# Stack of graph convolution layers over an edge list, with anchor attention

A Trainium2 kernel in raw Bass, and a series of changes to it. Each change is traced through the code, then its result is given.

Node features are held in SBUF as 50 blocks of 128 rows (`X`, `H`, `O`, `T`, `A`), and the edges as 832 tiles taken four to a group. In `sum_pass` the Pool queue gathers source rows into four `G` buffers, the vector engine builds one-hot windows in `S`, the tensor engine multiplies them into two PSUM banks, and the vector engine adds the banks into `A`. In `block_loop` a block is staged in one of two `in_st` slots by the scalar or vector engine, transposed by the tensor engine, copied to `tT` by the scalar engine, multiplied by weights and evacuated by the vector engine, in the hop loops by the scalar engine as well. Every engine runs its own instruction stream, and only semaphore counts order one against another; `ch` makes the vector engine wait for its own instruction. `rest_pass` runs only where `rest_i` says that a group reaches past two blocks of destinations.

## The inputs

The reference program's inputs, by name, type and shape:

~~~text
x: float32 [6250, 128]
src: int32 [106250]
dst: int32 [106250]
edge_type_8: int32 [106250]
L0_gnn_Wl1: float32 [128, 128]
L0_gnn_bl1: float32 [128]
L0_gnn_Wr1: float32 [128, 128]
L0_gnn_gamma: float32 [128]
L0_gnn_beta: float32 [128]
L0_gnn_Wl2: float32 [128, 128]
L0_gnn_bl2: float32 [128]
L0_gnn_Wr2: float32 [128, 128]
L1_gnn_bases: float32 [2, 4, 128, 128]
L1_gnn_comp: float32 [2, 9, 4]
L1_gnn_root: float32 [2, 128, 128]
L1_gnn_bias: float32 [2, 128]
L2_gnn_W1: float32 [128, 128]
L2_gnn_b1: float32 [128]
L2_gnn_W2: float32 [128, 128]
L2_gnn_b2: float32 [128]
L2_gnn_gamma: float32 [128]
L2_gnn_beta: float32 [128]
L3_gnn_node_anchor: float32 [5, 128]
L3_gnn_attn_w: float32 [5, 128]
L3_gnn_attn_b: float32 [5]
L3_gnn_edge_anchor: float32 [5, 128]
L3_gnn_edge_w: float32 [5, 256]
L3_gnn_edge_b: float32 [5]
~~~

## The kernel

This version passes the check below. Parts that the changes do not touch are left out, as marked.

~~~python
import concourse.bass as bass
from concourse import mybir
from concourse.alu_op_type import AluOpType as ALU
from contextlib import ExitStack
FP = mybir.dt.float32
I32 = mybir.dt.int32
BF = mybir.dt.bfloat16
ACT = mybir.ActivationFunctionType
AX = mybir.AxisListType
P = 128
N = 6250
E = 106250
NB = 50
NPAD = NB * P
PAD_NODE = 49 * P - 1
TILES = 832
CHUNKS = 7
COLS = CHUNKS * P
GT = 4
GROUPS = TILES // GT
LOOK = GROUPS + 1
WINDOWS = NB // 2
ITERS = GROUPS // 4
R = 8
A5 = 5
PARTS = 3
B5 = PARTS * A5
DR = PARTS * R
D5 = 16
AW = P + R
NCHANNELS = float(P)
LAST = N - 48 * P
EPS = 1e-5
L2_EPS = 1e-12
CREDIT = 4
WEIGHT_LOADS = 25
NORM_DVE = 30
UB = 5
UW = UB * 2 * A5
def gnn_stack(nc, x, src, dst, edge_type, Wl1, bl1, Wr1, gamma0, beta0, Wl2, bl2, Wr2,
# ... lines 41 to 43 left out
    with ctx:
        def sb(name, cols, dt=FP, parts=P):
            return ctx.enter_context(nc.sbuf_tensor(name, [parts, cols], dt))
        def sem(name):
            return ctx.enter_context(nc.semaphore(name))
        def dram(name, shape, dt=FP):
            return nc.dram_tensor(name, shape, dt, kind="Internal").ap()
# ... lines 51 to 56 left out
        X = sb("X", NB * P)
        H = sb("H", NB * P)
        O = sb("O", NB * P)
        T = sb("T", NB * P)
        A = sb("A", NB * AW)
# ... lines 62 to 65 left out
        AF = A3[:, :, 0:P]
# ... lines 67 to 89 left out
        G = [sb(f"G{g}", GT * AW) for g in range(4)]
        G3 = [t[:, :].rearrange("p (j f) -> p j f", f=AW) for t in G]
        S = sb("S", 2 * GT * 2 * P)
# ... lines 93 to 99 left out
        WT = sb("WT", 4 * P)
        PRJ = sb("PRJ", P)
# ... lines 102 to 128 left out
        tmp_i = A[:, 1400 + COLS:1400 + 2 * COLS].bitcast(I32)
        src_f = A[:, 1400 + 2 * COLS:1400 + 3 * COLS]
        dst_f = A[:, 1400 + 3 * COLS:1400 + 4 * COLS]
        tmp_f = A[:, 1400 + 4 * COLS:1400 + 5 * COLS]
        row_stats = T[:, 0:NB * 6]
        even_mean, even_var, odd_mean, odd_var = (row_stats.rearrange("p (b s) -> p b s", s=6)[:, :, i] for i in (1, 2, 4, 5))
        mean, total, diff, neg_mean = (T[:, 320 + i * NB:320 + (i + 1) * NB] for i in range(4))
        mix = [T[:, 2048 + i * P:2048 + (i + 1) * P] for i in range(R + 1)]
        xw_out = [T[:, i * R * P:(i + 1) * R * P] for i in range(2)]
        cnt_i, cnt_d = (T[:, 2048 + i * NB * R:2048 + (i + 1) * NB * R].bitcast(I32) for i in range(2))
        oht = [[T[:, (2 * s + h) * GT * P // 2:(2 * s + h + 1) * GT * P // 2].bitcast(BF) for h in range(2)] for s in range(2)]
        ohe = [T[:, 4096 + s * GT * R:4096 + (s + 1) * GT * R].rearrange("p (j r) -> p j r", r=R) for s in range(2)]
        wsel = [T[:, 4224 + s * GT * PARTS * R:4224 + (s + 1) * GT * PARTS * R] for s in range(2)]
        rest_sel = wsel[0][:, 0:GT * R].rearrange("p (j r) -> p j r", r=R)
        L16 = 4 * GT
        S_l3 = T[:, 0:L16 * P].bitcast(BF).rearrange("p (j d) -> p j d", d=2 * P)
        PRo = T[:, 4096:4096 + NB * 15].rearrange("p (b a) -> p b a", a=15)
        PT = T[:, 4900:4900 + NB * R].rearrange("p (b a) -> p b a", a=R)
        U = S[:, 0:NB * 2 * A5]
# ... lines 148 to 154 left out
        Q = A[:, 5260:5260 + NB * A5]
# ... lines 156 to 165 left out
        psum = ctx.enter_context(nc.psum_tensor("psum", [P, 8 * 512], FP))
# ... lines 167 to 181 left out
        w_c = sem("w_c")
        prep_done = sem("prep_done")
        to_root = sem("to_root")
        rooted = sem("rooted")
        h_ready = sem("h_ready")
        h_first = sem("h_first")
        h_act = sem("h_act")
        row_stats_in = sem("row_stats_in")
        scales_ready = sem("scales_ready")
        residual = sem("residual")
        centred = sem("centred")
        squared = sem("squared")
        digits_ready = sem("digits_ready")
        mixed = sem("mixed")
        anchors_clear = sem("anchors_clear")
        anchors_in = sem("anchors_in")
        table_in = sem("table_in")
        to_sum = sem("to_sum")
        summed = sem("summed")
# ... lines 201 to 259 left out
        BY_DVE, BY_ACT = (SAGE1, SAGE2, GIN, PROJ), (SAGE1, SAGE2, HOP1, HOP2, ANCHOR)
        steps_of = lambda i: NB // UB if i == ANCHOR else NB
        NORM_ACT_STEPS = (NB - NORM_DVE) // 5
        MIX_STEPS = 15
        staged_d_before = lambda i: NB * sum(l < i for l in BY_DVE)
        staged_a_before = lambda i: NB * sum(l < i for l in BY_ACT)
        def in_pairs(eng, body, blocks=NB):
            for b in range(4):
                body(b, b % 2, b // 2)
            with eng.Fori(1, (blocks - 2) // 4) as it:
                for j in range(4):
                    body(it * 4 + j, j % 2, it * 2 + j // 2)
            for b in (blocks - 2, blocks - 1):
                body(b, b % 2, b // 2)
        def is_block(b, *these):
            return isinstance(b, int) and b in these
        class Chain:
            def __init__(self, eng, sem):
                self.eng, self.sem, self.n = eng, sem, 0
            def __call__(self, ins):
                self.n += 1
                ins.then_inc(self.sem, 1)
                self.eng.wait_ge(self.sem, self.n)
        def width_in(i):
            return 2 * P if i in (SAGE1, SAGE2) else P
        REST_SAGE1, REST_SAGE2, REST_WT, REST_HOP1, REST_HOP2, REST_GIN, REST_L3 = range(7)
        rest_sums_before = lambda z: {REST_SAGE1: 0, REST_SAGE2: 1, REST_HOP1: 2, REST_HOP2: 3, REST_GIN: 4, REST_L3: 5}[z]
        def if_rest(eng):
            return eng.If(eng.value_load(rest_i[0:1, 0:1], min_val=0, max_val=1) > 0)
        @block.sync
        def _(sp):
# ... lines 291 to 294 left out
            for a, arr in enumerate((src, dst, edge_type)):
                sp.dma_start(raw3[a][:, 0:6, :], arr[0:full].rearrange("(c t p) -> t c p", p=P, c=6)).then_inc(edges_in, 16)
                sp.dma_start(raw3[a][0:whole, 6, :], arr[full:full + whole * P].rearrange("(t p) -> t p", p=P)).then_inc(edges_in, 16)
                sp.dma_start(raw3[a][whole:whole + 1, 6, 0:rest], arr[full + whole * P:E].rearrange("(o p) -> o p", o=1)).then_inc(edges_in, 16)
            sp.dma_start(X3[:, 0:48, :], x[0:48 * P, :].rearrange("(b p) f -> p b f", p=P)).then_inc(x_in, 16)
            sp.dma_start(X3[0:LAST, 48, :], x[48 * P:N, :]).then_inc(x_in, 16)
            loads = [(w_raw[:, i, :], w) for i, w in enumerate((Wl1, Wr1, Wl2, Wr2))]
            loads += [(w_raw[0:A5, 4, :], attn_w), (w_raw[A5:2 * A5, 4, :], edge_w[:, 0:P]),
# ... lines 303 to 323 left out
            def store_h(first, last):
                in_table = h_table.rearrange("(b p) f -> p b f", p=P)
                sp.dma_start(in_table[:, first:last, :], H3[:, first:last, :]).then_inc(table_in, 16)
            def store_normed(v, norm, first):
                sp.wait_ge(h_first, first)
                store_h(0, NORM_DVE // 2)
                sp.wait_ge(h_ready, v)
                store_h(NORM_DVE // 2, NORM_DVE)
                sp.wait_ge(h_act, NORM_ACT_STEPS * norm)
# ... lines 333 to 335 left out
            store_h(0, NB // 2)
            sp.wait_ge(h_ready, 2)
            store_h(NB // 2, NB)
            sp.wait_ge(dst_out, 16)
# ... lines 340 to 369 left out
            sp.wait_ge(evac_d, half + 2)
            sp.dma_start(out[0:NB // 2 * P, :].rearrange("(b p) f -> p b f", p=P), X3[:, 0:NB // 2, :]).then_inc(stored, 16)
            sp.wait_ge(evac_d, NB * ANCHOR + NB // UB + 2)
            sp.dma_start(out[NB // 2 * P:48 * P, :].rearrange("(b p) f -> p b f", p=P), X3[:, NB // 2:48, :]).then_inc(stored, 16)
# ... lines 374 to 376 left out
        def _(pool):
# ... lines 378 to 381 left out
            def gather(to, table, idx, done):
                nc.gpsimd.indirect_dma_start(out=to, out_offset=None, in_=table,
                                             in_offset=bass.IndirectOffsetOnAxis(ap=idx, axis=0)).then_inc(done, 16)
# ... lines 385 to 391 left out
            def gather_rest(z, *tables):
                with if_rest(pool):
                    if z in (REST_WT, REST_L3):
                        pool.wait_ge(rest_table_in, 16 if z == REST_WT else 32)
                    with pool.Fori(0, GROUPS) as k:
                        pool.wait_ge(rest_staged, (k + 1) * len(tables) + z * GROUPS)
                        pool.sem_inc(pool_turn, 1)
                        for i, (t, w) in enumerate(tables):
# ... lines 400 to 446 left out
        def _(act):
            def sqrt(to, of, v):
                act.wait_ge(to_root, v)
                nc.scalar.activation(to, of, ACT.Sqrt).then_inc(rooted, 1)
            def stage_pass(q, idx, more=None):
                with act.Fori(0, ITERS) as it:
                    for g in range(4):
# ... lines 454 to 458 left out
            def one_hot_rows(q, it, g, to, used, used_at, meanwhile=None):
# ... lines 460 to 462 left out
                nc.scalar.activation(to[0], dst_b[g % 2][:, :], ACT.Abs, bias=neg_row[0][:, bass.ds(k, 1)])
                nc.scalar.activation(to[1], dst_b[g % 2][:, :], ACT.Abs, bias=neg_row[1][:, bass.ds(k, 1)]).then_inc(oht_abs, 1)
                if meanwhile:
                    meanwhile()
                act.wait_ge(oht_abs, q * GROUPS + k + 3)
                nc.scalar.activation(to[0], to[0], ACT.Relu, bias=1.0, scale=-1.0)
                nc.scalar.activation(to[1], to[1], ACT.Relu, bias=1.0, scale=-1.0).then_inc(oht_ready, 1)
            def block_loop(i, stage_block=None, late=None):
                w = width_in(i)
                parts = UW if i == ANCHOR else P
                steps = steps_of(i)
                def body(b, s, pair):
                    n = NB * i + b
                    if stage_block and is_block(b, 0):
                        act.wait_ge(transposed, n + 2)
                        stage_block(b, s).then_inc(staged_a, 1)
                    if stage_block and not is_block(b, steps - 1):
                        act.wait_ge(transposed, n + 2)
                        stage_block(b + 1, 1 - s).then_inc(staged_a, 1)
                    act.wait_ge(transposed, n + 3)
                    if i != GIN:
                        act.wait_ge(multiplied, n + 1)
                    elif not is_block(b, 0, 1):
                        act.wait_ge(hidden, b - 1)
                    cols = P if i == ANCHOR else w
                    nc.scalar.activation(tT[s][0:parts, 0:cols], bank[6 + s][0:parts, 0:cols], ACT.Copy).then_inc(t_copied, 1)
                    if late and not is_block(b, 0):
                        late(b - 1, 1 - s, pair - 1 + s)
                in_pairs(act, body, steps)
                if late:
                    late(NB - 1, 1, NB // 2 - 1)
            def normalise(norm):
                act.wait_ge(scales_ready, norm)
                with act.Fori(0, NORM_ACT_STEPS) as it:
                    for j in range(5):
                        b = it * 5 + NORM_DVE + j
# ... lines 499 to 501 left out
            def squares(norm):
                for half in range(2):
                    act.wait_ge(centred, 2 * (norm - 1) + half + 1)
                    at = slice(half * NB // 2, (half + 1) * NB // 2)
                    nc.scalar.activation(H3[:, at, :], T3[:, at, :], ACT.Square).then_inc(squared, 1)
            def stage_h(cols):
                return lambda b, s: nc.scalar.activation(in_st[s][:, cols], H[:, bass.ds(b * P, P)], ACT.Copy)
# ... lines 509 to 526 left out
            sqrt(sd[:, :], var[:, :], 3)
            act.wait_ge(h_ready, 2)
            stage_pass(1, src_i, lambda it, g: one_hot_rows(0, it, g, oht[g % 2], looked_up, it * 4 + g + 1))
            block_loop(SAGE2, stage_h(slice(P, 2 * P)))
# ... lines 531 to 533 left out
            for l in range(2):
                def evacuate(m, s, pair):
# ... lines 536 to 538 left out
                    nc.scalar.activation(xw_out[s][:, 4 * P:8 * P], bank[3 + 2 * s][:, :], ACT.Copy).then_inc(evac_a, 1)
                act.wait_ge(h_ready, 3 + l)
                act.wait_ge(h_act, NORM_ACT_STEPS * 2)
                block_loop(HOP1 + l, stage_h(slice(0, P)), evacuate)
                stage_pass(2 + l, xw_i)
            sqrt(stat2[:, :], stat[:, :], 6)
            normalise(3)
            act.wait_ge(h_ready, 5)
            stage_pass(4, src_i)
            def relu_hidden(m, s, pair):
                act.wait_ge(hidden, m + 1)
                act.wait_ge(multiplied, NB * GIN + m + 1)
                nc.scalar.activation(zT[s][:, :], bank[4 + s][:, 0:P], ACT.Relu, bias=b1c[:, :]).then_inc(hidden_c, 1)
# ... lines 552 to 555 left out
            normalise(4)
            act.wait_ge(h_ready, 6)
            block_loop(PROJ)
            act.wait_ge(soft_in, 1)
            nc.scalar.activation(n5[0], n5[0], ACT.Exp).then_inc(soft_exp, 1)
            def stage_16(it, u):
                act.wait_ge(logits_done, it + 1)
                nc.scalar.activation(stage16[u][:, :], src_i[:, bass.ds(it * L16, L16)], ACT.Copy).then_inc(idx16, 1)
            def rows_ahead(it, u, g):
                lo = lo_l3[u][:, g * GT:(g + 1) * GT, :]
                def source_distances():
                    act.wait_ge(scattered, 4 if isinstance(it, int) else it * 4 + g - 3)
                    for j in range(GT):
                        last = nc.scalar.activation(lo[:, j, :], iota[:, 0:P], ACT.Abs,
# ... lines 570 to 573 left out
                if g < 2:
                    act.wait_ge(lo_abs, it * 2 + g + 1)
                    nc.scalar.activation(lo, lo, ACT.Relu, bias=1.0, scale=-1.0).then_inc(lo_ready, 1)
            stage_16(0, 0)
            stage_16(1, 1)
# ... lines 579 to 625 left out
            def first_blocks(k, groups):
                return nc.values_load_multi_w_load_instructions(
                    blk_i[0:1, bass.ds(k, groups)], engines=[mybir.EngineType.PE], min_val=0, max_val=NB - 2)[1]
            def sum_pass(q, cols, more=None):
                with pe.Fori(0, ITERS) as it:
                    at = first_blocks(it * 4, 4) if more else None
                    for g in range(4):
                        k = it * 4 + g
                        if more:
                            more(k, g, at[g])
                        pe.wait_ge(windows_ready, LOOK * q + k + 1)
                        pe.wait_ge(gathered[g], 64 * (ITERS * q + it + 1))
                        pe.wait_ge(sums_added, LOOK * q + k + 1)
                        for h in range(2):
                            for j in range(GT):
                                last = nc.tensor.matmul(bank[g % 2][:, h * AW:h * AW + cols],
                                                        S3[g % 2][:, j, h * P:(h + 1) * P], G3[g][:, j, 0:cols],
                                                        start=(j == 0), stop=(j == GT - 1))
                        last.then_inc(windows_summed, 1)
            def rest_pass(z, cols):
                with if_rest(pe):
                    with pe.Fori(0, GROUPS) as k:
                        pe.wait_ge(rest_gathered[z], 16 * GT * (k + 1))
                        pe.sem_inc(pe_turn, 1)
                        with pe.Fori(0, WINDOWS) as w:
                            pe.wait_ge(rest_windows, (k + rest_sums_before(z) * GROUPS) * WINDOWS + w + 1)
                            for h in range(2):
                                for j in range(GT):
                                    last = nc.tensor.matmul(bank[0][:, h * AW:h * AW + cols], S3[0][:, j, h * P:(h + 1) * P],
                                                            G3[0][:, j, 0:cols], start=(j == 0), stop=(j == GT - 1))
                            last.then_inc(rest_summed, 1)
# ... lines 657 to 665 left out
            def block_loop(i, products, first=None):
                w = width_in(i)
                lag = 2 if first else 1
                def body(b, s, pair):
                    n = NB * i + b
                    if i in BY_DVE:
                        pe.wait_ge(staged_d, staged_d_before(i) + b + 1)
                    if i in BY_ACT:
                        pe.wait_ge(staged_a, staged_a_before(i) + b + 1)
                    pe.wait_ge(t_copied, n + 1)
                    if w == 2 * P:
                        nc.tensor.transpose(bank[6 + s][:, 0:P], in_st[s][:, 0:P], ident[:, :])
                        last = nc.tensor.transpose(bank[6 + s][:, P:2 * P], in_st[s][:, P:2 * P], ident[:, :])
                    else:
                        last = nc.tensor.transpose(bank[6 + s][0:w, 0:P], in_st[s][:, 0:w], ident[:, :])
                    last.then_inc(transposed, 1)
                    if first and not is_block(b, 0):
                        early(b - 1, 1 - s)
                    if not is_block(b, *range(lag)):
                        product(b - lag, (s + lag) % 2)
                def early(m, s):
                    pe.wait_ge(t_copied, NB * i + m + 3)
                    first(m, s)
                def product(m, s):
                    if not first:
                        pe.wait_ge(t_copied, NB * i + m + 3)
                    pe.wait_ge(evac_d, NB * i + m + 1)
                    products(m, s).then_inc(multiplied, 1)
                in_pairs(pe, body, steps_of(i))
                if first:
                    early(NB - 1, 1)
                for m in range(steps_of(i) - lag, steps_of(i)):
                    product(m, m % 2)
            def sage(wl, wr):
                def products(m, s):
                    nc.tensor.matmul(bank[2 + s][:, 0:P], tT[s][:, 0:P], WT[:, wl * P:(wl + 1) * P], start=True, stop=False)
                    return nc.tensor.matmul(bank[2 + s][:, 0:P], tT[s][:, P:2 * P], WT[:, wr * P:(wr + 1) * P], start=False, stop=True)
# ... lines 703 to 711 left out
            def gin_hidden(m, s):
                if not is_block(m, 0, 1):
                    pe.wait_ge(hidden_c, m - 1)
                nc.tensor.matmul(bank[4 + s][:, 0:P], W1s[:, :], tT[s][:, 0:P], start=True, stop=True).then_inc(hidden, 1)
            def gin(m, s):
                pe.wait_ge(hidden_c, m + 1)
                return nc.tensor.matmul(bank[2 + s][:, 0:P], zT[s][:, :], W2s[:, :], start=True, stop=True)
            def node_sums(v):
                pe.wait_ge(to_sum, v)
                nc.tensor.matmul(bank[4][:, 0:P], ones[:, :], part[:, :], start=True, stop=True).then_inc(summed, 1)
# ... lines 722 to 752 left out
            def by_source(u, t):
                return nc.tensor.matmul(bank[2][:, 0:245], lo_l3[u][:, t, :], M_l3[:, t, :],
                                        start=False, stop=False, skip_group_check=True)
# ... lines 756 to 802 left out
            def anchor_sums(m, s):
                nc.tensor.matmul(bank[2 + 2 * s][:, 0:3 * P], tT[s][0:UW, 0:P], anchors[:, 0:3 * P], start=True, stop=True)
                return nc.tensor.matmul(bank[3 + 2 * s][:, 0:(UB - 3) * P], tT[s][0:UW, 0:P], anchors[:, 3 * P:UB * P], start=True, stop=True)
# ... lines 806 to 808 left out
        def _(dve):
            V = nc.vector
# ... lines 811 to 816 left out
            def root(ins):
                roots[0] += 1
                ins.then_inc(to_root, 1)
                dve.wait_ge(rooted, roots[0])
            def node_sum(ins):
                sums[0] += 1
                ins.then_inc(to_sum, 1)
                dve.wait_ge(summed, sums[0])
# ... lines 825 to 831 left out
            V.memset(raw_i[2], 0).then_inc(cleared, 1)
            V.memset(X3[:, 48:NB, :], 0.0).then_inc(cleared, 1)
            V.memset(w_raw[:, 4, :], 0.0).then_inc(cleared, 1)
            ch(V.memset(wt[:, :], 0.0))
            V.memset(ones[:, :], 1.0).then_inc(ident_done, 1)
            dve.wait_ge(consts, 2)
            V.tensor_scalar(ident[:, :], iota[:, 0:P], iota_p[:, :], None, ALU.is_equal).then_inc(ident_done, 1)
            ch(V.tensor_scalar(row_mask[:, :], iota_p[:, :], float(LAST), None, ALU.is_lt))
            dve.wait_ge(edges_in, 9 * 16)
# ... lines 841 to 853 left out
                for half, cols in enumerate((4 * P, 3 * P)):
                    ch(V.tensor_reduce(to[:, half * P:half * P + cols // GT],
                                       bank[4 + 2 * i + half][:, 0:cols].rearrange("p (g j) -> p g j", j=GT), AX.X, op))
            ch(V.tensor_copy(blk_i[:, :], lo_g[:, 0:GROUPS + 4]))
            NG = COLS // GT
            dve.wait_ge(edges_c, 6)
            grouped = lambda t: t.rearrange("p (g j) -> p g j", j=GT)
            ch(V.scalar_tensor_tensor(grouped(dl[:, :]), over(lo_g[:, :], NG, GT), -float(P), grouped(dst_f), ALU.mult, ALU.add))
            ch(V.tensor_copy(src_i[:, :], src_f))
            dve.wait_ge(w_c, 2)
            dve.wait_ge(dst_out, 16)
            V.memset(stat[:, :], 0.0).then_inc(prep_done, 1)
            dve.wait_ge(prep_done, 1)
            stats_taken = [0]
            normed = [0]
            def all_row_stats(of):
                with dve.Fori(0, NB // 10) as it:
                    for j in range(10):
                        b = it * 10 + j
# ... lines 873 to 876 left out
            def layer_norm(part=None):
                normed[0] += 1
                all_row_stats(X)
                V.tensor_tensor(total[:, :], even_var, odd_var, ALU.add)
                V.tensor_tensor(diff[:, :], even_mean, odd_mean, ALU.subtract)
                ch(V.tensor_tensor(mean[:, :], even_mean, odd_mean, ALU.add))
                V.tensor_tensor(diff[:, :], diff[:, :], diff[:, :], ALU.mult)
                ch(V.tensor_scalar(mean[:, :], mean[:, :], 0.5, None, ALU.mult))
                ch(V.scalar_tensor_tensor(total[:, :], diff[:, :], P / 4.0, total[:, :], ALU.mult, ALU.add))
                V.tensor_scalar(stat[:, :], total[:, :], 1.0 / NCHANNELS, EPS, ALU.mult, ALU.add).then_inc(to_root, 1)
                roots[0] += 1
                mine = slice(0, NORM_DVE)
                of_block = lambda t, at: t[:, at].unsqueeze(2).broadcast_to([P, at.stop - at.start, P])
                ch(V.tensor_tensor(H3[:, mine, :], X3[:, mine, :], of_block(mean, mine), ALU.subtract))
                dve.wait_ge(rooted, roots[0])
                ch(V.reciprocal(stat2[:, :], stat2[:, :]))
                V.scalar_tensor_tensor(neg_mean[:, :], mean[:, :], -1.0, stat2[:, :], ALU.mult, ALU.mult).then_inc(scales_ready, 1)
                for at, ready in ((slice(0, NORM_DVE // 2), h_first), (slice(NORM_DVE // 2, NORM_DVE), h_ready)):
                    V.scalar_tensor_tensor(H3[:, at, :], H3[:, at, :], 0.0, of_block(stat2, at), ALU.max, ALU.mult).then_inc(ready, 1)
            def wait_for_normed(v):
                dve.wait_ge(h_ready, v)
                dve.wait_ge(h_act, NORM_ACT_STEPS * normed[0])
            norms = [0]
            def batch_norm(gamma, beta):
                def mask(t3):
                    ch(V.tensor_scalar(t3[:, 48, :], t3[:, 48, :], row_mask[:, :], None, ALU.mult))
                    return V.memset(t3[:, 49, :], 0.0)
                halves = [slice(0, NB // 2), slice(NB // 2, NB)]
                over_blocks = lambda t: t.unsqueeze(1).broadcast_to([P, NB // 2, P])
                ch(mask(O3))
                node_sum(V.reduce_sum(part[:, :], by_feature(O), AX.X))
                ch(V.tensor_scalar(mu[:, :], bank[4][:, 0:P], 1.0 / N, None, ALU.mult))
                V.tensor_tensor(T3[:, halves[0], :], O3[:, halves[0], :], over_blocks(mu[:, :]), ALU.subtract).then_inc(centred, 1)
                ch(V.tensor_tensor(T3[:, halves[1], :], O3[:, halves[1], :], over_blocks(mu[:, :]), ALU.subtract))
                mask(T3).then_inc(centred, 1)
                for half, to in enumerate((part, var)):
                    dve.wait_ge(squared, 2 * norms[0] + half + 1)
                    last = V.reduce_sum(to[:, :], H3[:, halves[half], :].rearrange("p b f -> p f b"), AX.X)
                ch(last)
                norms[0] += 1
                node_sum(V.tensor_tensor(part[:, :], part[:, :], var[:, :], ALU.add))
                root(V.tensor_scalar(var[:, :], bank[4][:, 0:P], 1.0 / N, EPS, ALU.mult, ALU.add))
                ch(V.reciprocal(sd[:, :], sd[:, :]))
                ch(V.tensor_tensor(sd[:, :], sd[:, :], gamma, ALU.mult))
                scale = lambda at: V.tensor_tensor(T3[:, at, :], T3[:, at, :], over_blocks(sd[:, :]), ALU.mult)
                return halves, scale, over_blocks(beta)
            def sum_pass(q, weights=None, more=None, beside=()):
                cols = AW if q == 0 else P
                def windows(k, gslot, s):
                    relation = over(et_f[:, bass.ds(k * GT, GT)], GT, R)
                    if q == 0:
                        V.tensor_tensor(G3[gslot][:, :, P:AW], iota[:, 0:R].unsqueeze(1).broadcast_to([P, GT, R]), relation, ALU.is_equal)
                    if q == 1:
                        V.tensor_tensor(ohe[s], iota[:, 0:R].unsqueeze(1).broadcast_to([P, GT, R]), relation, ALU.is_equal)
                    for j in range(GT):
                        row = dl[:, bass.ds(k * GT + j, 1)]
                        if weights is None:
                            last = V.tensor_scalar(S3[s][:, j, :], iota[:, :], row, None, ALU.is_equal)
                        else:
                            last = V.tensor_scalar(S3[s][:, j, :], iota[:, :], row, weights[:, bass.ds(k * GT + j, 1)], ALU.is_equal, ALU.mult)
                    last.then_inc(windows_ready, 1)
                V.memset(A[:, :], 0.0).then_inc(sums_added, 1)
                windows(0, 0, 0)
                def iteration(it, beside):
                    at = [dve.value_load(blk_i[0:1, bass.ds(it * 4 + g, 1)], min_val=0, max_val=NB - 2) for g in range(4)]
                    for g in range(4):
                        k = it * 4 + g
                        windows(k + 1, (g + 1) % 4, (g + 1) % 2)
                        dve.wait_ge(windows_summed, GROUPS * q + k + 1 + CREDIT)
                        dve.wait_ge(sums_added, LOOK * q + k + 2)
                        to = A[:, bass.ds(at[g] * AW, 2 * AW)].rearrange("p (h f) -> p h f", f=AW)[:, :, 0:cols]
                        V.tensor_tensor(to, to, bank[g % 2][:, 0:2 * AW].rearrange("p (h f) -> p h f", f=AW)[:, :, 0:cols],
                                        ALU.add).then_inc(sums_added, 1)
                        if more:
                            more(k, g)
                        if g < len(beside):
                            beside[g](it)
                with dve.Fori(0, NB if beside else ITERS) as it:
                    iteration(it, beside)
                if beside:
                    with dve.Fori(NB, ITERS) as it:
                        iteration(it, ())
                dve.wait_ge(sums_added, LOOK * (q + 1) + 1)
            class Steps:
                def __init__(self, sem, k, steps):
                    self.sem, self.at, self.n, self.steps = sem, k * steps, 0, steps
                def __call__(self, ins):
                    self.n += 1
                    assert self.n <= self.steps
                    ins.then_inc(self.sem, 1)
                    dve.wait_ge(self.sem, self.at + self.n)
            def take_rest(then, k):
# ... lines 969 to 972 left out
                then(V.tensor_scalar(rest4[:, :], rest4[:, :], 1.0, None, ALU.subtract))
            def rest_window(z, k, w, to, sums, weights=None, columns=None):
                n = (k + rest_sums_before(z) * GROUPS) * WINDOWS + w + 1
                for j in range(GT):
# ... lines 977 to 983 left out
                if to is not None:
                    V.tensor_tensor(to, to, sums, ALU.add).then_inc(rest_added, 1)
                    dve.wait_ge(rest_added, n)
                V.tensor_scalar(rest4[:, :], rest4[:, :], 2.0 * P, None, ALU.subtract).then_inc(rest_shift, 1)
                dve.wait_ge(rest_shift, n)
            def rest_pass(z, idx, cols, weights=None):
                with if_rest(dve):
                    with dve.Fori(0, GROUPS) as k:
                        then = Steps(rest_step[z], k, 5)
                        V.tensor_copy(stage[0][:, :], idx[:, bass.ds(k * GT, GT)]).then_inc(rest_staged, 1)
                        take_rest(then, k)
                        if cols == AW:
                            then(V.tensor_tensor(G3[0][:, :, P:AW], iota[:, 0:R].unsqueeze(1).broadcast_to([P, GT, R]),
                                                 over(et_f[:, bass.ds(k * GT, GT)], GT, R), ALU.is_equal))
                        else:
                            then(V.tensor_copy(rest_w[:, :], rest4[:, :]))
                        dve.sem_inc(dve_turn, 1)
                        with dve.Fori(0, WINDOWS) as w:
                            pair = lambda t: t.rearrange("p (h f) -> p h f", f=AW)[:, :, 0:cols]
                            rest_window(z, k, w, pair(A[:, bass.ds(w * 2 * AW, 2 * AW)]), pair(bank[0][:, 0:2 * AW]), weights, S3[0])
# ... lines 1004 to 1027 left out
            def rest_attention():
                with if_rest(dve):
                    V.memset(rest_w[:, :], 0.0).then_inc(rest_table, 1)
                    dve.wait_ge(rest_table, 2)
                    with dve.Fori(0, GROUPS) as k:
                        then = Steps(rest_step[REST_L3], k, 21)
                        V.tensor_copy(stage[0][:, :], src_i[:, bass.ds(k * GT, GT)]).then_inc(rest_staged, 1)
                        take_rest(then, k)
                        then(V.tensor_scalar(rest_w[:, :], rest4[:, :], 0.0, None, ALU.max))
# ... lines 1037 to 1041 left out
                        then(V.reduce_max(m4, z4, AX.X))
                        V.tensor_tensor(z4, z4, over(m4, GT, A5), ALU.subtract).then_inc(rest_soft, 1)
                        dve.wait_ge(rest_exp, k + 1)
                        then(V.reduce_sum(r4, y4, AX.X))
# ... lines 1046 to 1061 left out
            def pick_weights(k, g):
# ... lines 1063 to 1066 left out
                dve.wait_ge(wt_picked, k + 1)
                V.reduce_sum(wt[:, bass.ds(k * GT, GT)], wsel[g % 2].rearrange("p (j d) -> p j d", d=DR), AX.X).then_inc(wt_done, 1)
            def block_loop(i, evacuate, stage_block=None, lag=1):
                def body(b, s, pair):
                    if stage_block and is_block(b, 0):
                        dve.wait_ge(transposed, NB * i + 2)
                        stage_block(b, s).then_inc(staged_d, 1)
                    if stage_block and not is_block(b, steps_of(i) - 1):
                        dve.wait_ge(transposed, NB * i + b + 2)
                        stage_block(b + 1, 1 - s).then_inc(staged_d, 1)
                    if not is_block(b, *range(lag)):
                        out_of_psum(b - lag, (s + lag) % 2, pair - 1 if lag == 2 else pair - 1 + s)
                def out_of_psum(m, s, pair):
                    dve.wait_ge(multiplied, NB * i + m + 3)
                    evacuate(m, s, pair).then_inc(evac_d, 1)
                in_pairs(dve, body, steps_of(i))
                for m in range(steps_of(i) - lag, steps_of(i)):
                    out_of_psum(m, m % 2, m // 2)
                dve.wait_ge(evac_d, NB * i + steps_of(i) + 2)
            def at_block(t, b):
                return t[:, bass.ds(b * P, P)]
            def sage(i, bias):
# ... lines 1089 to 1094 left out
                           lambda b, s: V.tensor_scalar(in_st[s][:, 0:P], A[:, bass.ds(b * AW, P)], inv_deg[:, bass.ds(b, 1)], None, ALU.mult))
                ch(V.bn_stats(row_stats[:, (NB - 1) * 6:], at_block(O, NB - 1)))
                V.tensor_tensor(total[:, :], even_var, odd_var, ALU.add)
                V.tensor_tensor(diff[:, :], even_mean, even_mean, ALU.mult)
                ch(V.tensor_tensor(mean[:, :], odd_mean, odd_mean, ALU.mult))
                ch(V.tensor_tensor(mean[:, :], mean[:, :], diff[:, :], ALU.add))
                root(V.scalar_tensor_tensor(stat[:, :], mean[:, :], P / 2.0, total[:, :], ALU.mult, ALU.add))
                ch(V.tensor_scalar(stat2[:, :], stat2[:, :], L2_EPS, None, ALU.max))
                ch(V.reciprocal(stat2[:, :], stat2[:, :]))
            def source_columns():
                ch(V.scalar_tensor_tensor(tmp_f, et_f[:, :], float(NPAD), src_f, ALU.mult, ALU.add))
                ch(V.tensor_copy(xw_i[:, :], tmp_f))
                ch(V.tensor_scalar(tmp_i, src_i[:, :], 7, None, ALU.logical_shift_right))
                ch(V.tensor_copy(src_hi[:, :], tmp_i))
                ch(V.scalar_tensor_tensor(neg_lo[:, :], src_hi[:, :], -float(P), src_f, ALU.mult, ALU.add))
                ch(V.tensor_scalar(tmp_f, dl[:, :], 2.0 * P, None, ALU.is_lt))
                ch(V.scalar_tensor_tensor(neg_lo[:, :], neg_lo[:, :], 1.0, tmp_f, ALU.add, ALU.mult))
                ch(V.tensor_scalar(neg_lo[:, :], neg_lo[:, :], -1.0, 1.0, ALU.mult, ALU.add))
                for h in range(2):
                    ch(V.tensor_scalar(neg_row[h][:, :], lo_g[:, 0:GROUPS + 4], -float(P), iota_p[:, :], ALU.mult, ALU.subtract))
                    if h:
                        ch(V.tensor_scalar(neg_row[h][:, :], neg_row[h][:, :], float(P), None, ALU.subtract))
                ch(V.tensor_tensor(tmp_f[:, 0:GROUPS], hi_g[:, 0:GROUPS], lo_g[:, 0:GROUPS], ALU.subtract))
                ch(V.reduce_max(rest_f[:, :], tmp_f[:, 0:GROUPS], AX.X))
                ch(V.tensor_scalar(rest_f[:, :], rest_f[:, :], 2.0, None, ALU.is_ge))
                ch(V.tensor_copy(rest_i[:, :], rest_f[:, :]))
            dve.wait_ge(x_in, 32)
            layer_norm()
            source_columns()
            wait_for_normed(1)
            sum_pass(0)
            rest_pass(REST_SAGE1, src_i, AW)
            cnt3 = A3[:, :, P:AW]
            inv3 = inv_cnt[:, :].rearrange("p (b r) -> p b r", r=R)
            ch(V.reduce_sum(inv_deg[:, :], cnt3, AX.X))
            ch(V.tensor_scalar(inv_deg[:, :], inv_deg[:, :], 1.0, None, ALU.max))
            ch(V.reciprocal(inv_deg[:, :], inv_deg[:, :]))
            sage(SAGE1, BL1)
# ... lines 1133 to 1135 left out
            for at, ready in zip(halves, (h_first, h_ready)):
                ch(scale(at))
                V.tensor_tensor(H3[:, at, :], T3[:, at, :], beta, ALU.add).then_inc(ready, 1)
            dve.wait_ge(h_ready, 2)
            ch(V.tensor_copy(cnt_i[:, :].rearrange("p (b r) -> p b r", r=R), cnt3))
            for d, mask in enumerate((0xFF, 0xFF00, 0xFF0000)):
# ... lines 1142 to 1154 left out
            ch(V.reciprocal(wt[:, 0:TILES], wt[:, 0:TILES]))
            rest_weights()
            wait_for_normed(3)
            for l in range(2):
                def evacuate(m, s, pair):
                    if not (l == 0 and isinstance(pair, int) and pair == 0):
                        dve.wait_ge(xw_stored[s], 16 * ((NB // 2) * l + pair))
                    V.tensor_copy(xw_out[s][:, 0:4 * P], bank[2 + 2 * s][:, :])
                    return V.tensor_tensor(at_block(O, m), bank[s][:, 0:P], (B10, B11)[l], ALU.add)
                def halve(t):
                    return lambda b: V.tensor_scalar(at_block(t, b), at_block(t, b), 0.5, None, ALU.mult)
                def add_half_input(b):
                    V.scalar_tensor_tensor(at_block(X, b), at_block(H, b), 0.5, at_block(X, b), ALU.mult, ALU.add).then_inc(residual, 1)
                def add_half_self(b):
                    dve.wait_ge(residual, b + 1)
                    V.scalar_tensor_tensor(at_block(X, b), at_block(O, b), 0.5, at_block(X, b), ALU.mult, ALU.add)
                block_loop(HOP1 + l, evacuate)
                sum_pass(2 + l, weights=wt, beside=(halve(H), halve(O)) if l == 0 else (add_half_input, add_half_self))
                rest_pass(REST_HOP1 + l, xw_i, P, wt)
                if l == 0:
                    ch(V.scalar_tensor_tensor(T3, AF, 0.5, O3, ALU.mult, ALU.add))
                    V.scalar_tensor_tensor(H3, T3, 0.0, H3, ALU.max, ALU.add).then_inc(h_ready, 1)
                    dve.wait_ge(h_ready, 4)
                else:
                    ch(V.scalar_tensor_tensor(X3, AF, 0.5, X3, ALU.mult, ALU.add))
            layer_norm()
            wait_for_normed(5)
            sum_pass(4, beside=(lambda b: V.tensor_tensor(at_block(X, b), at_block(X, b), BE2, ALU.add),))
            rest_pass(REST_GIN, src_i, P)
            block_loop(GIN, lambda m, s, pair: V.tensor_tensor(at_block(O, m), bank[2 + s][:, 0:P], B2, ALU.add),
                       lambda b, s: V.tensor_tensor(in_st[s][:, 0:P], A[:, bass.ds(b * AW, P)], at_block(H, b), ALU.add), lag=2)
            halves, scale, _ = batch_norm(GA2, BE2)
            for at in halves:
                ch(scale(at))
            ch(V.tensor_tensor(X3, X3, T3, ALU.add))
            layer_norm()
            wait_for_normed(6)
            block_loop(PROJ, lambda m, s, pair: V.tensor_copy(T[:, bass.ds(m * 15 + 4096, 15)], bank[2 + s][:, 0:15]),
                       lambda b, s: V.tensor_copy(in_st[s][:, 0:P], at_block(H, b)))
            anchors_of = lambda t: t.unsqueeze(1).broadcast_to([P, NB, A5])
            ch(V.memset(PT, 0.0))
# ... lines 1196 to 1201 left out
            ch(V.reduce_max(stat[:, :], n5[0], AX.X))
            V.tensor_tensor(n5[0], n5[0], over(stat[:, :], NB, A5), ALU.subtract).then_inc(soft_in, 1)
            dve.wait_ge(soft_exp, 1)
            ch(V.reduce_sum(stat[:, :], n5[0], AX.X))
# ... lines 1206 to 1209 left out
            STEPS = 9
            with dve.Fori(0, ITERS // 2) as i2:
                for u in range(2):
# ... lines 1213 to 1220 left out
                    def columns(g):
                        dve.wait_ge(scattered_d, it * 4 + g + 1)
                        for t in range(g * GT, (g + 1) * GT):
                            V.tensor_scalar(S_l3[:, t, :], iota[:, :], dl[:, bass.ds(it * L16 + t, 1)], None, ALU.is_equal)
# ... lines 1225 to 1246 left out
                    then(V.reduce_max(m5, z5, AX.X))
                    V.tensor_tensor(z5, z5, over(m5, L16, A5), ALU.subtract).then_inc(soft_in, 1)
                    for g in range(3):
                        columns(g)
# ... lines 1251 to 1262 left out
                    split(b5, d5, b5p, interleaved)
            dve.wait_ge(lo_ready, 2 * (ITERS + 1))
            dve.wait_ge(scattered_d, GROUPS + 4)
            rest_attention()
# ... lines 1267 to 1278 left out
_INS = ['x', 'src', 'dst', 'edge_type_8', 'L0_gnn_Wl1', 'L0_gnn_bl1', 'L0_gnn_Wr1', 'L0_gnn_gamma', 'L0_gnn_beta',
# ... lines 1280 to 1282 left out
def kernel(**inputs):
# ... lines 1284 to 1289 left out
    for name in _INS:
        a = _np.ascontiguousarray(inputs[name])
        arrays[f"in_{name}"] = a
        args.append(nc.dram_tensor(f"in_{name}", a.shape, _mybir.dt.from_np(a.dtype), kind="ExternalInput").ap())
    args.append(nc.dram_tensor("out_x", (N, P), FP, kind="ExternalOutput").ap())
# ... lines 1295 to 1298 left out
~~~

## The check

Each version is built for the chip and then run in the instruction-level simulator with its race detector on. The run must end, and the outputs must be finite and agree with the reference within bounds. A version can fail by a data race (a PSUM bank conflict among them), a semaphore race, a deadlock, NaN or inf, wrong values, a read of memory that it has not written, or a refusal by the build. The simulator fills memory that was never written with NaN and refuses most reads of bytes that still belong to an earlier tile.

## Change 1, to the kernel above

~~~diff
--- before.py
+++ after.py
@@ -188,7 +188,6 @@
         h_act = sem("h_act")
         row_stats_in = sem("row_stats_in")
         scales_ready = sem("scales_ready")
-        residual = sem("residual")
         centred = sem("centred")
         squared = sem("squared")
         digits_ready = sem("digits_ready")
@@ -266,9 +265,9 @@
         def in_pairs(eng, body, blocks=NB):
             for b in range(4):
                 body(b, b % 2, b // 2)
-            with eng.Fori(1, (blocks - 2) // 4) as it:
-                for j in range(4):
-                    body(it * 4 + j, j % 2, it * 2 + j // 2)
+            with eng.Fori(2, blocks // 2 - 1) as it:
+                body(it * 2, 0, it)
+                body(it * 2 + 1, 1, it)
             for b in (blocks - 2, blocks - 1):
                 body(b, b % 2, b // 2)
         def is_block(b, *these):
@@ -1161,29 +1160,27 @@
                         dve.wait_ge(xw_stored[s], 16 * ((NB // 2) * l + pair))
                     V.tensor_copy(xw_out[s][:, 0:4 * P], bank[2 + 2 * s][:, :])
                     return V.tensor_tensor(at_block(O, m), bank[s][:, 0:P], (B10, B11)[l], ALU.add)
-                def halve(t):
-                    return lambda b: V.tensor_scalar(at_block(t, b), at_block(t, b), 0.5, None, ALU.mult)
-                def add_half_input(b):
-                    V.scalar_tensor_tensor(at_block(X, b), at_block(H, b), 0.5, at_block(X, b), ALU.mult, ALU.add).then_inc(residual, 1)
-                def add_half_self(b):
-                    dve.wait_ge(residual, b + 1)
-                    V.scalar_tensor_tensor(at_block(X, b), at_block(O, b), 0.5, at_block(X, b), ALU.mult, ALU.add)
                 block_loop(HOP1 + l, evacuate)
-                sum_pass(2 + l, weights=wt, beside=(halve(H), halve(O)) if l == 0 else (add_half_input, add_half_self))
+                sum_pass(2 + l, weights=wt)
                 rest_pass(REST_HOP1 + l, xw_i, P, wt)
+                ch(V.tensor_tensor(T3, AF, O3, ALU.add))
                 if l == 0:
-                    ch(V.scalar_tensor_tensor(T3, AF, 0.5, O3, ALU.mult, ALU.add))
-                    V.scalar_tensor_tensor(H3, T3, 0.0, H3, ALU.max, ALU.add).then_inc(h_ready, 1)
+                    ch(V.tensor_scalar(T3, T3, 0.0, 0.5, ALU.max, ALU.mult))
+                    V.scalar_tensor_tensor(H3, H3, 0.5, T3, ALU.mult, ALU.add).then_inc(h_ready, 1)
                     dve.wait_ge(h_ready, 4)
                 else:
-                    ch(V.scalar_tensor_tensor(X3, AF, 0.5, X3, ALU.mult, ALU.add))
+                    ch(V.tensor_scalar(T3, T3, 0.5, None, ALU.mult))
+                    ch(V.scalar_tensor_tensor(T3, H3, 0.5, T3, ALU.mult, ALU.add))
+                    ch(V.tensor_tensor(X3, X3, T3, ALU.add))
             layer_norm()
             wait_for_normed(5)
-            sum_pass(4, beside=(lambda b: V.tensor_tensor(at_block(X, b), at_block(X, b), BE2, ALU.add),))
+            sum_pass(4)
             rest_pass(REST_GIN, src_i, P)
             block_loop(GIN, lambda m, s, pair: V.tensor_tensor(at_block(O, m), bank[2 + s][:, 0:P], B2, ALU.add),
                        lambda b, s: V.tensor_tensor(in_st[s][:, 0:P], A[:, bass.ds(b * AW, P)], at_block(H, b), ALU.add), lag=2)
-            halves, scale, _ = batch_norm(GA2, BE2)
+            halves, scale, beta = batch_norm(GA2, BE2)
+            for at in halves:
+                V.tensor_tensor(X3[:, at, :], X3[:, at, :], beta, ALU.add)
             for at in halves:
                 ch(scale(at))
             ch(V.tensor_tensor(X3, X3, T3, ALU.add))
~~~

The change rolls the in_pairs loop by two blocks instead of four and replaces the beside work on H, O and X with whole-tensor steps after the passes. Two things are to be checked: whether in_pairs still visits every block once with the same slot and pair, and whether the beta additions to X3 have completed before X3 is added to T3.

With 50 blocks the written-out bodies take blocks 0 to 3, 48 and 49. `eng.Fori(2, blocks // 2 - 1)` gives `it` the values 2 to 23, so its two bodies take blocks 4 to 47 with slots 0 and 1 and pair `it`. With 10 steps `it` is 2 and 3, which is blocks 4 to 7. Each block comes once, with `b % 2` and `b // 2`, and the blocks `is_block` tests for remain plain integers.

The two beta additions on `X3` carry no semaphore. Behind them stand two `ch(scale(at))`, each of which makes the vector engine wait, and only then `ch(V.tensor_tensor(X3, X3, T3, ALU.add))`. The Trainium skill, under "VectorE: DVE Perf Modes", states that a semaphore or one intervening instruction removes a stale same-engine read; here two instructions, each awaited by semaphore, intervene.

The hop steps keep their sums: 0.5·max(A + O, 0) + 0.5·H for `l == 0`, and X + 0.5·(A + O) + 0.5·H otherwise, with `ch` or `h_ready` awaited between steps. The write of `T3` is new for `l == 1`, but the kernel at the top makes one at the same point for `l == 0`, after the same calls.

Verdict: it passes the check.

Result: the version passed the check.

## Change 2, on top of change 1

~~~diff
--- before.py
+++ after.py
@@ -475,9 +475,6 @@
                     if stage_block and is_block(b, 0):
                         act.wait_ge(transposed, n + 2)
                         stage_block(b, s).then_inc(staged_a, 1)
-                    if stage_block and not is_block(b, steps - 1):
-                        act.wait_ge(transposed, n + 2)
-                        stage_block(b + 1, 1 - s).then_inc(staged_a, 1)
                     act.wait_ge(transposed, n + 3)
                     if i != GIN:
                         act.wait_ge(multiplied, n + 1)
@@ -485,6 +482,8 @@
                         act.wait_ge(hidden, b - 1)
                     cols = P if i == ANCHOR else w
                     nc.scalar.activation(tT[s][0:parts, 0:cols], bank[6 + s][0:parts, 0:cols], ACT.Copy).then_inc(t_copied, 1)
+                    if stage_block and not is_block(b, steps - 1):
+                        stage_block(b + 1, 1 - s).then_inc(staged_a, 1)
                     if late and not is_block(b, 0):
                         late(b - 1, 1 - s, pair - 1 + s)
                 in_pairs(act, body, steps)
@@ -859,6 +858,22 @@
             grouped = lambda t: t.rearrange("p (g j) -> p g j", j=GT)
             ch(V.scalar_tensor_tensor(grouped(dl[:, :]), over(lo_g[:, :], NG, GT), -float(P), grouped(dst_f), ALU.mult, ALU.add))
             ch(V.tensor_copy(src_i[:, :], src_f))
+            ch(V.scalar_tensor_tensor(tmp_f, et_f[:, :], float(NPAD), src_f, ALU.mult, ALU.add))
+            ch(V.tensor_copy(xw_i[:, :], tmp_f))
+            ch(V.tensor_scalar(tmp_i, src_i[:, :], 7, None, ALU.logical_shift_right))
+            ch(V.tensor_copy(src_hi[:, :], tmp_i))
+            ch(V.scalar_tensor_tensor(neg_lo[:, :], src_hi[:, :], -float(P), src_f, ALU.mult, ALU.add))
+            ch(V.tensor_scalar(tmp_f, dl[:, :], 2.0 * P, None, ALU.is_lt))
+            ch(V.scalar_tensor_tensor(neg_lo[:, :], neg_lo[:, :], 1.0, tmp_f, ALU.add, ALU.mult))
+            ch(V.tensor_scalar(neg_lo[:, :], neg_lo[:, :], -1.0, 1.0, ALU.mult, ALU.add))
+            for h in range(2):
+                ch(V.tensor_scalar(neg_row[h][:, :], lo_g[:, 0:GROUPS + 4], -float(P), iota_p[:, :], ALU.mult, ALU.subtract))
+                if h:
+                    ch(V.tensor_scalar(neg_row[h][:, :], neg_row[h][:, :], float(P), None, ALU.subtract))
+            ch(V.tensor_tensor(tmp_f[:, 0:GROUPS], hi_g[:, 0:GROUPS], lo_g[:, 0:GROUPS], ALU.subtract))
+            ch(V.reduce_max(rest_f[:, :], tmp_f[:, 0:GROUPS], AX.X))
+            ch(V.tensor_scalar(rest_f[:, :], rest_f[:, :], 2.0, None, ALU.is_ge))
+            ch(V.tensor_copy(rest_i[:, :], rest_f[:, :]))
             dve.wait_ge(w_c, 2)
             dve.wait_ge(dst_out, 16)
             V.memset(stat[:, :], 0.0).then_inc(prep_done, 1)
@@ -919,7 +934,7 @@
                 ch(V.tensor_tensor(sd[:, :], sd[:, :], gamma, ALU.mult))
                 scale = lambda at: V.tensor_tensor(T3[:, at, :], T3[:, at, :], over_blocks(sd[:, :]), ALU.mult)
                 return halves, scale, over_blocks(beta)
-            def sum_pass(q, weights=None, more=None, beside=()):
+            def sum_pass(q, weights=None, more=None):
                 cols = AW if q == 0 else P
                 def windows(k, gslot, s):
                     relation = over(et_f[:, bass.ds(k * GT, GT)], GT, R)
@@ -936,7 +951,7 @@
                     last.then_inc(windows_ready, 1)
                 V.memset(A[:, :], 0.0).then_inc(sums_added, 1)
                 windows(0, 0, 0)
-                def iteration(it, beside):
+                with dve.Fori(0, ITERS) as it:
                     at = [dve.value_load(blk_i[0:1, bass.ds(it * 4 + g, 1)], min_val=0, max_val=NB - 2) for g in range(4)]
                     for g in range(4):
                         k = it * 4 + g
@@ -948,13 +963,6 @@
                                         ALU.add).then_inc(sums_added, 1)
                         if more:
                             more(k, g)
-                        if g < len(beside):
-                            beside[g](it)
-                with dve.Fori(0, NB if beside else ITERS) as it:
-                    iteration(it, beside)
-                if beside:
-                    with dve.Fori(NB, ITERS) as it:
-                        iteration(it, ())
                 dve.wait_ge(sums_added, LOOK * (q + 1) + 1)
             class Steps:
                 def __init__(self, sem, k, steps):
~~~

The change moves the scalar engine's staging of block b + 1 after the t_copied copy, adds source_columns' statements to the preparation, and drops beside from sum_pass. Two things are to be checked: whether act.wait_ge(transposed, n + 3) covers the reuse of in_st[1 - s], and whether the added statements find their inputs written and tmp_f and tmp_i free.

Block b + 1 is staged into `in_st[1 - s]`, whose earlier reader is block b - 1. `act.wait_ge(transposed, n + 3)` stands before the copy and so before the staging. `transposed` rises once per block, on the block's last transpose, and `n + 3` includes block b itself. The Trainium skill, under "TensorE: Matmul & The Clock Gate", states that matmuls complete in program order, so block b - 1 has been read. From this engine block b's transposes need the staging of block b and the copy of block b - 2, and both come before the wait, so it can be met. The counts stay 1 + 49 = 50.

In the preparation `dl` and `src_i` are each written under `ch` just before, and `lo_g` has already fed `blk_i`. `dve.wait_ge(edges_c, 6)` stands above the added statements; the line that writes `et_f` and the loop header that names `hi_g` are among those left out. `tmp_i`, `src_f` and `tmp_f` are columns 2296–3191, 3192–4087 and 4984–5879 of `A`, which are disjoint. Each use of a temporary follows its own write under `ch`. `source_columns` later recomputes the same values from unchanged inputs.

`sum_pass` keeps 52 trips of four groups: 1 + 208 = `LOOK` counts of `sums_added`.

Verdict: it passes the check.

Result: the version passed the check.

## Change 3, on top of change 2

~~~diff
--- before.py
+++ after.py
@@ -135,7 +135,7 @@
         mean, total, diff, neg_mean = (T[:, 320 + i * NB:320 + (i + 1) * NB] for i in range(4))
         mix = [T[:, 2048 + i * P:2048 + (i + 1) * P] for i in range(R + 1)]
         xw_out = [T[:, i * R * P:(i + 1) * R * P] for i in range(2)]
-        cnt_i, cnt_d = (T[:, 2048 + i * NB * R:2048 + (i + 1) * NB * R].bitcast(I32) for i in range(2))
+        cnt_i, cnt_d = (T[:, i * NB * R:(i + 1) * NB * R].bitcast(I32) for i in range(2))
         oht = [[T[:, (2 * s + h) * GT * P // 2:(2 * s + h + 1) * GT * P // 2].bitcast(BF) for h in range(2)] for s in range(2)]
         ohe = [T[:, 4096 + s * GT * R:4096 + (s + 1) * GT * R].rearrange("p (j r) -> p j r", r=R) for s in range(2)]
         wsel = [T[:, 4224 + s * GT * PARTS * R:4224 + (s + 1) * GT * PARTS * R] for s in range(2)]
@@ -1108,26 +1108,8 @@
                 root(V.scalar_tensor_tensor(stat[:, :], mean[:, :], P / 2.0, total[:, :], ALU.mult, ALU.add))
                 ch(V.tensor_scalar(stat2[:, :], stat2[:, :], L2_EPS, None, ALU.max))
                 ch(V.reciprocal(stat2[:, :], stat2[:, :]))
-            def source_columns():
-                ch(V.scalar_tensor_tensor(tmp_f, et_f[:, :], float(NPAD), src_f, ALU.mult, ALU.add))
-                ch(V.tensor_copy(xw_i[:, :], tmp_f))
-                ch(V.tensor_scalar(tmp_i, src_i[:, :], 7, None, ALU.logical_shift_right))
-                ch(V.tensor_copy(src_hi[:, :], tmp_i))
-                ch(V.scalar_tensor_tensor(neg_lo[:, :], src_hi[:, :], -float(P), src_f, ALU.mult, ALU.add))
-                ch(V.tensor_scalar(tmp_f, dl[:, :], 2.0 * P, None, ALU.is_lt))
-                ch(V.scalar_tensor_tensor(neg_lo[:, :], neg_lo[:, :], 1.0, tmp_f, ALU.add, ALU.mult))
-                ch(V.tensor_scalar(neg_lo[:, :], neg_lo[:, :], -1.0, 1.0, ALU.mult, ALU.add))
-                for h in range(2):
-                    ch(V.tensor_scalar(neg_row[h][:, :], lo_g[:, 0:GROUPS + 4], -float(P), iota_p[:, :], ALU.mult, ALU.subtract))
-                    if h:
-                        ch(V.tensor_scalar(neg_row[h][:, :], neg_row[h][:, :], float(P), None, ALU.subtract))
-                ch(V.tensor_tensor(tmp_f[:, 0:GROUPS], hi_g[:, 0:GROUPS], lo_g[:, 0:GROUPS], ALU.subtract))
-                ch(V.reduce_max(rest_f[:, :], tmp_f[:, 0:GROUPS], AX.X))
-                ch(V.tensor_scalar(rest_f[:, :], rest_f[:, :], 2.0, None, ALU.is_ge))
-                ch(V.tensor_copy(rest_i[:, :], rest_f[:, :]))
             dve.wait_ge(x_in, 32)
             layer_norm()
-            source_columns()
             wait_for_normed(1)
             sum_pass(0)
             rest_pass(REST_SAGE1, src_i, AW)
~~~

The change moves cnt_i and cnt_d to the start of T and deletes source_columns with its call, leaving the preparation's copy of its statements. Two things are to be checked: whether every result of source_columns is still written before its first reader, and whether cnt_i and cnt_d share no bytes of T with a buffer, such as oht, in use at the same time.

The preparation's copy of the statements runs on the vector engine before `layer_norm()`, and each `ch` waits for its instruction to complete. The scalar engine reads `neg_row` after `act.wait_ge(h_ready, 2)` and `xw_i` after `act.wait_ge(h_ready, 3 + l)`, counts that the vector engine raises later. Deleting `source_columns` leaves these values written in time.

`cnt_i` is now columns 0 to 399 of `T` and `cnt_d` columns 400 to 799. `oht` has four pieces of `GT * P // 2` = 256 columns, 0 to 1023, and `oht[0][0]` is columns 0 to 255. The vector engine raises `h_ready` to 2 with the second half of `H3`, waits for it, then copies the counts into `cnt_i` and goes through the masks `0xFF`, `0xFF00`, `0xFF0000`.

The scalar engine waits for the same `h_ready` 2 and enters `stage_pass(1, ...)`, where `one_hot_rows` writes `to[0]`, which is `oht[0][0]`. That count precedes the whole digit work, and the `used` wait that the call passes, `looked_up` at 1 for the first group, is for the reuse of `oht`, so the `Abs` write is unordered against the use of `cnt_i` in the same bytes. The counts can be overwritten before their digits are taken.

Verdict: it fails with a data race.

Result: the version failed with a data race.

~~~text
RaceCondition: Single-core race (core 0)
WRITE(T) without proper synchronization with prior op READ(T) which is DVE instruction #1554, but this WRITE is only synchronized with DVE instructions through #1548.
Prior Instruction I-5908 : DVE TensorScalarPtr wait:S[dve_done]>=57 out=[dt.int32@T_set+400:[[6400, 128], [1, 400]]] in=[dt.int32@T_set:[[6400, 128], [1, 400]], 16711680] op0=AluOpType.bitwise_and reverse0=False op1=AluOpType.bypass reverse1=False apply_transpose=False is_tensor_scalar_addr=False is_scalar_tensor_tensor=False is_tensor_tensor_scan=False negate_second_output=False  update:S[dve_done]++1
[cut]
~~~

## Change 4, on top of change 2

~~~diff
--- before.py
+++ after.py
@@ -1108,26 +1108,8 @@
                 root(V.scalar_tensor_tensor(stat[:, :], mean[:, :], P / 2.0, total[:, :], ALU.mult, ALU.add))
                 ch(V.tensor_scalar(stat2[:, :], stat2[:, :], L2_EPS, None, ALU.max))
                 ch(V.reciprocal(stat2[:, :], stat2[:, :]))
-            def source_columns():
-                ch(V.scalar_tensor_tensor(tmp_f, et_f[:, :], float(NPAD), src_f, ALU.mult, ALU.add))
-                ch(V.tensor_copy(xw_i[:, :], tmp_f))
-                ch(V.tensor_scalar(tmp_i, src_i[:, :], 7, None, ALU.logical_shift_right))
-                ch(V.tensor_copy(src_hi[:, :], tmp_i))
-                ch(V.scalar_tensor_tensor(neg_lo[:, :], src_hi[:, :], -float(P), src_f, ALU.mult, ALU.add))
-                ch(V.tensor_scalar(tmp_f, dl[:, :], 2.0 * P, None, ALU.is_lt))
-                ch(V.scalar_tensor_tensor(neg_lo[:, :], neg_lo[:, :], 1.0, tmp_f, ALU.add, ALU.mult))
-                ch(V.tensor_scalar(neg_lo[:, :], neg_lo[:, :], -1.0, 1.0, ALU.mult, ALU.add))
-                for h in range(2):
-                    ch(V.tensor_scalar(neg_row[h][:, :], lo_g[:, 0:GROUPS + 4], -float(P), iota_p[:, :], ALU.mult, ALU.subtract))
-                    if h:
-                        ch(V.tensor_scalar(neg_row[h][:, :], neg_row[h][:, :], float(P), None, ALU.subtract))
-                ch(V.tensor_tensor(tmp_f[:, 0:GROUPS], hi_g[:, 0:GROUPS], lo_g[:, 0:GROUPS], ALU.subtract))
-                ch(V.reduce_max(rest_f[:, :], tmp_f[:, 0:GROUPS], AX.X))
-                ch(V.tensor_scalar(rest_f[:, :], rest_f[:, :], 2.0, None, ALU.is_ge))
-                ch(V.tensor_copy(rest_i[:, :], rest_f[:, :]))
             dve.wait_ge(x_in, 32)
             layer_norm()
-            source_columns()
             wait_for_normed(1)
             sum_pass(0)
             rest_pass(REST_SAGE1, src_i, AW)
~~~

The change deletes source_columns and its call after the first layer_norm, leaving the same statements in the preparation. Two things are to be checked: whether xw_i, neg_lo, neg_row and rest_i keep their preparation values until their last readers, and whether readers of rest_i and xw_i on other engines are still ordered after those writes.

In the version it starts from, the 15 statements ran twice from the same inputs, so the second run rewrote equal values. The stretch that the first values must now survive runs from the preparation to the end of `layer_norm()`. That function's printed writes go to `total`, `diff`, `mean` and `neg_mean` in `T`, and to `stat`, `stat2` and `H3`. The memset of `A` in `sum_pass(0)` destroys `src_f`, `tmp_i` and `tmp_f`, which are inputs and temporaries of finished statements. `xw_i`, `neg_lo`, `neg_row` and `rest_i` keep their contents.

Each of the 15 preparation statements is under `ch`, which raises a count at completion and waits for it. So all 15 have landed before `prep_done`, and before every later count of the vector engine. The scalar engine takes `neg_row` behind `h_ready` 2 and `xw_i` behind `h_ready` 3 and 4. A reader of `rest_i` that was ordered after the deleted write is ordered after the earlier one by the same count. `Chain` numbers its waits while the program is built, so 15 fewer increments go with 15 fewer waits.

Verdict: it passes the check.

Result: the version passed the check.
